# A change to a kernel

A Trainium2 kernel in Tile for eight cores. Each change is traced through the code before it is run; then its result is given, and at the end why.

## The inputs

From the reference program:

~~~python
kernel_name = 'mk_decoder_preln_d1_seqx_r4_a1b0ee'
~~~

The reference program's inputs, by name, type and shape, before any split over the cores:

~~~text
x: bfloat16 [4, 1024, 256]
ctx_1024: bfloat16 [4, 64, 256]
L0_attn_W_in: bfloat16 [256, 1024]
L0_attn_dw_kernel: bfloat16 [4, 512]
L0_attn_pw_kernel: bfloat16 [512, 512]
L0_attn_conv_bias: bfloat16 [512]
L0_attn_W_x: bfloat16 [512, 32]
L0_attn_W_dt: bfloat16 [16, 512]
L0_attn_b_dt: bfloat16 [512]
L0_attn_A_log: bfloat16 [512, 8]
L0_attn_D: bfloat16 [512]
L0_attn_W_out: bfloat16 [512, 256]
L0_xattn_Wq: bfloat16 [256, 1024]
L0_xattn_Wk: bfloat16 [256, 1024]
L0_xattn_Wv: bfloat16 [256, 1024]
L0_xattn_Wo: bfloat16 [1024, 256]
L0_xattn_bo: bfloat16 [256]
L0_ffn_wr: bfloat16 [256, 8]
L0_ffn_br: bfloat16 [8]
L0_ffn_w1: bfloat16 [8, 256, 1024]
L0_ffn_b1: bfloat16 [8, 1024]
L0_ffn_w2: bfloat16 [8, 1024, 256]
L0_ffn_b2: bfloat16 [8, 256]
~~~

## The kernel

This version passes the check below. Parts that the changes do not touch are left out, as marked.

~~~python
import concourse.bass as bass
from concourse import mybir
from concourse.libnrt import (
    PhysicalAddress,
    get_dma_mask_from_physical,
    logical_to_physical_core_id,
)
dt = mybir.dt
AF = mybir.ActivationFunctionType
OP = mybir.AluOpType
AX = mybir.AxisListType
ENG = mybir.EngineType
f32, f32r, bf16, f16, i32, u32 = dt.float32, dt.float32r, dt.bfloat16, dt.float16, dt.int32, dt.uint32
NARM = 512
NE = 8
NS = 704
NO = 3
BLK = [(0, 512), (512, 256), (768, 256)]
ROW0 = [0, 2, 3]
NB = len(BLK)
def input_shard_spec():
    b = ("core_a", "core_b")
# ... lines 23 to 32 left out
    }
def route(arm, src, dst):
    node = arm.node_id_4
    base = (arm.logical - arm.logical % 8) % 128
    ph = logical_to_physical_core_id(base + dst, node)
    me = logical_to_physical_core_id(base + src, node)
    mask = get_dma_mask_from_physical(me, ph)
    pa = PhysicalAddress.from_phys(ph, node_id=node)
    return dict(pid=pa.pnc, routing_id=pa.rid, dma_engine_mask=mask), bin(mask).count("1")
def kernel(tc, ins, outs):
# ... lines 43 to 47 left out
    ):
        xp_own = X.tile([32, 2, 512], f32, name="xp_own", offset=57344)
        xp_peer = X.tile([32, 2, 512], f32, name="xp_peer", offset=61440)
        yx = [K.tile([128, 4, ln // 2], f32r, name=f"yx{i}") for i, (_, ln) in enumerate(BLK)]
        gat = [nc.dram_tensor(f"gat_dram{i}", [8, 128, 256], bf16, kind="Internal") for i in range(4)]
        fin = K.tile([128, 4, 256], bf16, name="fin")
# ... lines 54 to 59 left out
def body(tc, nc, ins, out, K, X, cc, xp_own, xp_peer, yx, gat, fin):
    V, S, G, T, D = nc.vector, nc.scalar, nc.gpsimd, nc.tensor, nc.sync
    x, ctx = ins["x"], ins["ctx_1024"]
    Win, dw, pw = ins["L0_attn_W_in"], ins["L0_attn_dw_kernel"], ins["L0_attn_pw_kernel"]
    xb = X.tile([128, 8, 256], bf16, name="xb", offset=0)
    xv = x[0].rearrange("(t p) d -> p t d", p=128)
    winx = X.tile([128, 2, 512], bf16, name="winx", offset=4096)
    pwb = X.tile([128, 4, 256], bf16, name="pwb", offset=6144)
    dwr = X.tile([4, 512], bf16, name="dwr", offset=51200)
# ... lines 69 to 73 left out
    wxb = X.tile([128, 2, 32], bf16, name="wxb", offset=49408)
# ... lines 75 to 77 left out
    wzb = X.tile([128, 2, 256], bf16, name="wzb", offset=48128)
    D.dma_start(wzb[:], Win[:, bass.ds(half * 256 + 512, 256)].rearrange("(c p) e -> p c e", p=128))
    wdtb = X.tile([16, 256], bf16, name="wdtb", offset=50688)
    D.dma_start(wdtb[:], ins["L0_attn_W_dt"][:, :])
    vecb = K.tile([128, 3, 2], bf16, name="vecb")
    for i, n in enumerate(("L0_attn_conv_bias", "L0_attn_b_dt", "L0_attn_D")):
        D.dma_start(vecb[:, i, :], ins[n].rearrange("(c p) -> p c", p=128))
    alb = K.tile([128, 2, 8], bf16, name="alb")
    D.dma_start(alb[:], ins["L0_attn_A_log"].rearrange("(c p) n -> p c n", p=128))
    idf = K.tile([128, 128], f32, name="idf")
    G.memset(idf[:], 0.0)
    G.affine_select(out=idf[:], in_=idf[:], pattern=[[-1, 128]], compare_op=OP.not_equal, fill=1.0, base=0, channel_multiplier=1)
    idb = K.tile([128, 128], bf16, name="idb")
    S.copy(idb[:], idf[:])
    idr = K.tile([128, 128], f32r, name="idr")
    S.copy(idr[:], idf[:])
    onesr = K.tile([1, 128], bf16, name="onesr")
    V.memset(onesr[:], 1.0)
    epsb = K.tile([128, 1], f32, name="epsb")
    V.memset(epsb[:], 1e-5)
    zeros = K.tile([128, 512], bf16, name="zeros")
    V.memset(zeros[:], 0.0)
    mhalf = K.tile([128, 1], f32, name="mhalf")
    V.memset(mhalf[:], -0.5)
    xres = K.tile([128, 4, 256], bf16, name="xres")
    x2 = K.tile([128, 4, 256], f32, name="x2")
    l3b = K.tile([128, 4, 256], bf16, name="l3b")
    lg = K.tile([128, 4, 8], f32, name="lg")
    w1 = [None] * NE
    w2 = [None] * NE
    ENGS = {ENG.Activation, ENG.PE, ENG.DVE, ENG.Pool}
# ... lines 109 to 115 left out
    ):
        def sc_tile(shape, dtype=f32):
            return PC.tile(shape, dtype, name="pc", tag="pc")
        def pb_tile(shape, dtype=f32):
            return PD.tile(shape, dtype, name="pb", tag="pb")
        def pq_tile(shape, dtype=f32):
            return PM.tile(shape, dtype, name="mm", tag="mm")
        def py_tile(m, shape, dtype=f32):
            return PY.tile(shape, dtype, name=f"py{m}", tag=f"py{m}")
        turn = [0]
        def mm_tile(shape, dtype=f32):
            turn[0] += 1
            k = turn[0] % 8
            if k in (0, 2, 4):
                return pb_tile(shape, dtype)
            if k in (1, 5):
                return pq_tile(shape, dtype)
            if k == 3:
                return sc_tile(shape, dtype)
            return py_tile(0 if k == 6 else 1, shape, dtype)
        KT = X.tile([128, 8, 128], f32r, name="KT", offset=77824)
        VT = X.tile([128, 8, 128], bf16, name="VT", offset=81920)
        uT = X.tile([128, 2, 1027], f32r, name="uT", offset=28672)
        Pk = X.tile([128, 4, 4, 256], f32r, name="Pk", offset=12288)
        winT = X.tile([128, 4, 256], f32r, name="winT", offset=8192)
        Gw = X.tile([128, 2, 4, 256], f32r, name="Gw", offset=37888)
        xc, sz, delta = (
            [X.tile([128, 2, 512], dtype, name=f"{nm}{tb}", offset=o + 12288 * tb) for tb in range(2)]
            for nm, dtype, o in (("xc", f32r, 98304), ("sz", f32, 102400), ("delta", f32, 106496))
        )
        dwf = K.tile([128, 4, 4], f32, name="dwf")
        wx = X.tile([128, 2, 32], f32r, name="wx", offset=49152)
        wz = X.tile([128, 2, 256], f32r, name="wz", offset=46080)
        wdt = X.tile([16, 256], f32r, name="wdt", offset=49664)
        vec = C.tile([128, 3, 2], f32, name="vec")
        An = C.tile([128, 2, 8], f32, name="An")
        dD = C.tile([128, 2, 128], f32r, name="dD")
        bts = C.tile([128, 2, 4, 8], f32, name="bts")
        xds = C.tile([128, 2, 512], f32r, name="xds")
        hlast = C.tile([128, 2, 8, 1], f32, name="hlast")
        def pk(c, k, e):
            if e == "v":
                V.tensor_scalar(Pk[:, c, k, :], pwb[:, c, :], dwf[:, c, k : k + 1], None, op0=OP.mult)
            elif e == "s":
                S.activation(Pk[:, c, k, :], pwb[:, c, :], AF.Copy, scale=dwf[:, c, k : k + 1])
            else:
                G.tensor_scalar(Pk[:, c, k, :], pwb[:, c, :], dwf[:, c, k : k + 1], None, op0=OP.mult)
        us = {}
        def ln_rows(tb):
            st = R.tile([128, 4, 6], f32, name="st")
            mv = R.tile([128, 4, 2], f32, name="mv")
            for t in range(4):
                V.bn_stats(st[:, t, :], xb[:, tb * 4 + t, :])
                V.bn_aggr(mv[:, t, :], st[:, t, :])
            rs = R.tile([128, 4], f32, name="rs")
            S.activation(rs[:], mv[:, :, 1], AF.Sqrt, bias=epsb[:], scale=1.0)
            V.reciprocal(rs[:], rs[:])
            u = us[tb] = X.tile([128, 4, 256], f32r, name="u", bufs=2, offset=52224)
            for t in range(4):
                V.tensor_scalar(u[:, t, :], xb[:, tb * 4 + t, :], mv[:, t, 0:1], rs[:, t : t + 1], op0=OP.subtract, op1=OP.mult)
        def ln_T0(tb):
            for c in range(2):
                pt = mm_tile([128, 512])
                for t in range(4):
                    T.matmul(pt[:, t * 128 : (t + 1) * 128], us[tb][:, t, c * 128 : (c + 1) * 128], idr[:], start=True, stop=True)
                (S.copy if c else V.tensor_copy)(uT[:, c, 3 + tb * 512 : 3 + tb * 512 + 512], pt[:])
        def conv(tb, m):
            pc = mm_tile([128, 512])
            i = 0
            for c in range(2):
                for k in range(4):
                    T.matmul(pc[:], Gw[:, c, k, m * 128 : (m + 1) * 128], uT[:, c, tb * 512 + k : tb * 512 + k + 512], start=i == 0, stop=i == 7)
                    i += 1
            S.activation(xc[tb][:, m, :], pc[:], AF.Silu, bias=vec[:, 0, m : m + 1])
        def xdbl(tb):
            px = mm_tile([32, 512])
            for c in range(2):
                T.matmul(px[:], wx[:, c, :], xc[tb][:, c, :], start=c == 0, stop=c == 1)
            V.tensor_copy(xp_own[:, tb, :], px[:])
            for arm in tc.SwitchCoreId([ENG.Pool], n=NARM):
                r = arm.logical % 8
                to, n = route(arm, r, r ^ 1)
                cc.remote_dma(xp_peer[:, tb, :], xp_own[:, tb, :], remote_sem=cc.sems[tb], **to)
            cc.wait_inc(cc.sems[tb], n, acquire=[xp_peer[:, tb, :]])
        def zgate(tb, m):
            pz = mm_tile([128, 512])
            for c in range(2):
                T.matmul(pz[:], wz[:, c, m * 128 : (m + 1) * 128], uT[:, c, 3 + tb * 512 : 3 + tb * 512 + 512], start=c == 0, stop=c == 1)
            S.activation(sz[tb][:, m, :], pz[:], AF.Silu)
        def softplus(tb):
            V.tensor_add(xds[0:32, tb, :], xp_own[:, tb, :], xp_peer[:, tb, :])
            for m in range(2):
                pd = mm_tile([128, 512])
                T.matmul(pd[:], wdt[:, m * 128 : (m + 1) * 128], xds[0:16, tb, :], start=True, stop=True)
                S.activation(delta[tb][:, m, :], pd[:], AF.Softplus, bias=vec[:, 1, m : m + 1])
            pbt = mm_tile([128, 4, 8])
            for t in range(4):
                T.matmul(pbt[:, t, :], xds[:, tb, t * 128 : (t + 1) * 128], idr[:, 16:24], start=True, stop=True)
            V.tensor_copy(bts[:, tb], pbt[:])
        steps = [(b, n, m) for b in range(NB) for n in range(8) for m in range(2)]
        NK = len(steps)
        dus = {}
        bd, cbc, pbs, dAs, hs, hcs, pys, duT = {}, {}, {}, {}, {}, {}, {}, {}
        def span(b):
            t0, ln = BLK[b]
            return (t0 // 512, slice(t0 % 512, t0 % 512 + ln)), ln, ln // 128
        def do_du(b):
            (tb, ts), ln, _ = span(b)
            dus[b] = X.tile([128, 2, 512], f32r, name="du", offset=30720)
            duT[b] = X.tile([128, 4, 256], f32r, name="duT", bufs=2, offset=34816)
            for m in range(2):
                V.tensor_mul(dus[b][:, m, :ln], delta[tb][:, m, ts], xc[tb][:, m, ts].bitcast(f32))
        def do_du_T(b):
            du = dus[b]
            for t2 in range(BLK[b][1] // 256):
                pt = pq_tile([128, 512])
                for t in range(2):
                    for m in range(2):
                        o = (t2 * 2 + t) * 128
                        T.matmul(pt[:, (t * 2 + m) * 128 : (t * 2 + m + 1) * 128], du[:, m, o : o + 128], idr[:], start=True, stop=True)
                (V.tensor_copy if b == 0 and t2 else S.copy)(duT[b][:, t2 * 2 : t2 * 2 + 2, :], pt[:])
        def bcol(b, n):
            t0, ln = BLK[b]
            tb, q = divmod(t0 // 128, 4)
            return bts[:, tb, q : q + ln // 128, n : n + 1]
        def do_bd(b, n, eng):
            nt = span(b)[2]
            d = bd[b, n] = X.tile([128, 4, 128], f32r, name="bd", bufs=3, offset=0)
            if eng is S:
                for t in range(nt):
                    S.activation(d[:, t, :], idf[:], AF.Copy, scale=bcol(b, n)[:, t, :])
                return
            eng.tensor_tensor(
                d[:, :nt, :],
                idf[:].unsqueeze(1).to_broadcast([128, nt, 128]),
                bcol(b, n).to_broadcast([128, nt, 128]),
                op=OP.mult,
            )
        def do_cbc(b, n):
            t0, ln = BLK[b]
            pc = sc_tile([128, 512])
            T.matmul(pc[:, :ln], idr[:, 24 + n : 25 + n].to_broadcast([128, 128]), xds[:, t0 // 512, t0 % 512 : t0 % 512 + ln], start=True, stop=True)
            c = cbc[b, n] = X.tile([128, 512], f32, name="cbc", bufs=3, offset=43008)
            S.copy(c[:, :ln], pc[:, :ln])
        def do_dbu(k):
            b, n, m = steps[k]
            pb = pbs[k] = pb_tile([128, 512])
            for t in range(span(b)[2]):
                T.matmul(pb[:, t * 128 : (t + 1) * 128], duT[b][:, t, m * 128 : (m + 1) * 128], bd[b, n][:, t, :], start=True, stop=True)
        def do_dA(k):
            b, n, m = steps[k]
            (tb, ts), ln, _ = span(b)
            dA = dAs[k] = X.tile([128, 512], f32, name="dA", bufs=4, offset=6144)
            S.activation(dA[:, :ln], delta[tb][:, m, ts], AF.Exp, scale=An[:, m, n : n + 1])
        def do_scan(k):
            b, n, m = steps[k]
            ln = BLK[b][1]
            h = hs[k] = X.tile([128, 512], f32, name="h", bufs=4, offset=14336)
            init = 0.0 if b == 0 else hlast[:, m, n, :]
            V.tensor_tensor_scan(h[:, :ln], dAs[k][:, :ln], pbs[k][:, :ln], init, op0=OP.mult, op1=OP.add)
        def do_hc(k, eng):
            b, n, m = steps[k]
            ln = BLK[b][1]
            hc = hcs[k] = X.tile([128, 512], f32r, name="hc", bufs=4, offset=22528)
            eng.tensor_tensor(hc[:, :ln], hs[k][:, :ln], cbc[b, n][:, :ln], op=OP.mult)
            if b < NB - 1:
                eng.tensor_copy(hlast[:, m, n, :], hs[k][:, ln - 1 : ln])
        def do_acc(k):
            b, n, m = steps[k]
            ln = BLK[b][1]
            if n == 0:
                pys[b, m] = py_tile(m, [128, 512])
            T.matmul(pys[b, m][:, :ln], idr[:], hcs[k][:, :ln], start=n == 0, stop=False)
            T.matmul(pys[b, m][:, :ln], zeros[:, 0:128], zeros[:, :ln], start=False, stop=False)
        def finish(b, m):
# ... lines 291 to 293 left out
            yg = R.tile([128, 512], f32r, name="yg")
# ... lines 295 to 303 left out
            if m == 1:
                cc.wait_inc(cc.sems[6 + b], 2 * (n1 + n2), acquire=[yx[b][:]], expected_ns=3500)
        with tc.manual_schedule(engines=ENGS):
            G.memset(uT[:, :, 0:3].bitcast(f32), 0.0)
# ... lines 308 to 365 left out
        ctxb = K.tile([64, 256], bf16, name="ctxb")
        D.dma_start(ctxb[:], ctx[0])
        wkb = X.tile([128, 2, 1024], bf16, name="wkb", offset=65536)
        D.dma_start(wkb[:], ins["L0_xattn_Wk"].rearrange("(c p) e -> p c e", p=128))
        wqb = X.tile([128, 2, 1024], bf16, name="wqb", offset=69632)
        D.dma_start(wqb[:], ins["L0_xattn_Wq"].rearrange("(c p) e -> p c e", p=128))
        wvb = X.tile([128, 2, 1024], bf16, name="wvb", offset=73728)
        D.dma_start(wvb[:], ins["L0_xattn_Wv"].rearrange("(c p) e -> p c e", p=128))
        wob = X.tile([128, 8, 256], bf16, name="wob", offset=92160)
        D.dma_start(wob[:], ins["L0_xattn_Wo"].rearrange("(c p) e -> p c e", p=128))
        wo2b = X.tile([128, 4, 256], bf16, name="wo2b", offset=96256)
        D.dma_start(wo2b[:], ins["L0_attn_W_out"].rearrange("(c p) e -> p c e", p=128))
        for b, (t0, ln) in enumerate(BLK):
# ... lines 379 to 382 left out
        bob = K.tile([1, 256], bf16, name="bob")
        D.dma_start(bob[:], ins["L0_xattn_bo"].rearrange("(o e) -> o e", o=1))
        wrb = K.tile([128, 2, 8], bf16, name="wrb")
        D.dma_start(wrb[:], ins["L0_ffn_wr"].rearrange("(c p) e -> p c e", p=128))
        brb = K.tile([1, 8], bf16, name="brb")
        D.dma_start(brb[:], ins["L0_ffn_br"].rearrange("(o e) -> o e", o=1))
        b1b = K.tile([128, 1024], bf16, name="b1b")
        G.memset(b1b[:], 0.0)
        D.dma_start(b1b[0:8, :], ins["L0_ffn_b1"][:, :])
        b2b = K.tile([8, 256], bf16, name="b2b")
        D.dma_start(b2b[:], ins["L0_ffn_b2"][:, :])
        def load_w1(e):
            w1[e] = X.tile([128, 2, 1024], bf16, name=f"w1_{e}", offset=49152 + 4096 * e)
            D.dma_start(w1[e][:], ins["L0_ffn_w1"][e].rearrange("(c p) f -> p c f", p=128))
        def load_w2(e):
            w2[e] = X.tile([128, 8, 256], bf16, name=f"w2_{e}", offset=81920 + 4096 * e if e < 7 else 122880)
            D.dma_start(w2[e][:], ins["L0_ffn_w2"][e].rearrange("(k p) d -> p k d", p=128))
        for e in range(4):
            load_w1(e)
        wout = K.tile([128, 4, 256], f32r, name="wout")
        Mq = K.tile([128, 2, 1024], f32r, name="Mq")
        VW = K.tile([128, 8, 256], bf16, name="VW")
        wrr = K.tile([128, 2, 8], f32r, name="wrr")
        cT = K.tile([128, 2, 64], bf16, name="cT")
        def prep_attn():
            wqT = X.tile([128, 8, 256], f32r, name="wqT", offset=83968)
            pt = pq_tile([128, 2, 64], bf16)
            for c in range(2):
                T.transpose(pt[:, c, :], ctxb[:, c * 128 : (c + 1) * 128], idb[0:64, 0:64])
            yield
            S.copy(cT[:], pt[:])
            todo = []
            def kv(w, dst):
                pk = pq_tile([128, 8, 64])
                for j in range(8):
                    for c in range(2):
                        T.matmul(pk[:, j, :], w[:, c, j * 128 : (j + 1) * 128], cT[:, c, :], start=c == 0, stop=c == 1)
                def evac():
                    S.copy(dst[0:64, :, 0:64], pk[0:64])
                    S.copy(dst[64:128, :, 64:128], pk[64:128])
                return evac
            def qt(j2):
                pq = pq_tile([128, 2, 256], bf16)
                for j in range(2):
                    for c in range(2):
                        jj = j2 * 2 + j
                        T.transpose(pq[:, j, c * 128 : (c + 1) * 128], wqb[:, c, jj * 128 : (jj + 1) * 128], idb[:])
                return lambda: S.mul(wqT[:, j2 * 2 : j2 * 2 + 2, :], pq[:], 0.125)
            def mq(c, j2):
                pm = pq_tile([128, 512])
                for j in range(4):
                    jj = j2 * 4 + j
                    T.matmul(pm[:, j * 128 : (j + 1) * 128], wqT[:, jj, c * 128 : (c + 1) * 128], KT[:, jj, :], start=True, stop=True)
                return lambda: S.copy(Mq[:, c, j2 * 512 : (j2 + 1) * 512], pm[:])
            def vw(j2):
                pv = pq_tile([128, 2, 256])
                for j in range(2):
                    T.matmul(pv[:, j, :], VT[:, j2 * 2 + j, :], wob[:, j2 * 2 + j, :], start=True, stop=True)
                return lambda: S.copy(VW[:, j2 * 2 : j2 * 2 + 2, :], pv[:])
            work = [lambda j=j: qt(j) for j in range(2)] + [lambda: kv(wkb, KT), lambda: kv(wvb, VT)]
            work += [lambda j=j: qt(j) for j in range(2, 4)]
            work += [lambda j=j, c=c: mq(c, j) for j in range(2) for c in range(2)] + [lambda j=j: vw(j) for j in range(4)]
            last = None
            for w in work:
                nxt = w()
                if last:
                    last()
                last = nxt
                yield
            last()
            S.copy(wout[:], wo2b[:])
            S.copy(wrr[:], wrb[:])
            yield
        def rstd(src, mv, rs, st, tail):
            V.bn_stats(st[:], src)
            V.bn_aggr(mv[:], st[:])
            if tail:
                V.tensor_scalar(rs[:], mv[:, 1:2], 1e-5, None, op0=OP.add)
                G.tensor_tensor(rs[:], rs[:], mhalf[:], op=OP.pow)
                return
            S.activation(rs[:], mv[:, 1:2], AF.Ln, bias=epsb[:], scale=1.0)
            S.activation(rs[:], rs[:], AF.Exp, scale=-0.5)
        def post(tb, tk, tile):
            i = ROW0[tb] + tk
            p1 = tile([128, 256])
            for c in range(4):
                T.matmul(p1[:], yx[tb][:, c, tk * 128 : (tk + 1) * 128], wout[:, c, :], start=c == 0, stop=c == 3)
            yield
            x1 = R.tile([128, 256], f32, name="x1")
            adds[i] = V.tensor_add(x1[:], p1[:], xres[:, i, :])
            st = R.tile([128, 6], f32, name="st2")
            mv = R.tile([128, 2], f32, name="mv2")
            rs = R.tile([128, 1], f32, name="rs2")
            rstd(x1[:], mv, rs, st, tb == NB - 1)
            yield
            l2 = R.tile([128, 256], f32r, name="l2")
            V.tensor_scalar(l2[:], x1[:], mv[:, 0:1], rs[:], op0=OP.subtract, op1=OP.mult)
            pt = tile([128, 2, 128])
            for c in range(2):
                T.matmul(pt[:, c, :], l2[:, c * 128 : (c + 1) * 128], idr[:], start=True, stop=True)
            lT = R.tile([128, 2, 128], f32r, name="l2T")
            S.copy(lT[:], pt[:])
            yield
            ex = R.tile([128, 16, 64], bf16, name="ex")
            mx = R.tile([128, 16], f32, name="mx")
            su = R.tile([128, 16], f32, name="su")
            sub = R.tile([128, 16], bf16, name="sub")
            for hf in range(2):
                hh = slice(hf * 8, hf * 8 + 8)
                ps = tile([128, 8, 64])
                for c in range(2):
                    T.matmul(ps[:], lT[:, c, :], Mq[:, c, hf * 512 : (hf + 1) * 512], start=c == 0, stop=c == 1)
                yield
                V.tensor_reduce(mx[:, hh], ps[:], axis=AX.X, op=OP.max)
                sm = R.tile([128, 8, 64], f32, name="sm")
                V.tensor_tensor(sm[:], ps[:], mx[:, hh].unsqueeze(2).to_broadcast([128, 8, 64]), op=OP.subtract)
                S.activation(ex[:, hh, :], sm[:], AF.Exp)
            yield
            pa = tile([128, 8, 128], bf16)
            aT = R.tile([128, 8, 128], bf16, name="aT")
            for hf in range(2):
                hh = slice(hf * 8, hf * 8 + 8)
                V.tensor_reduce(su[:, hh], ex[:, hh, :], axis=AX.X, op=OP.add)
                with nc.allow_low_precision("softmax weights are bf16"):
                    V.reciprocal(sub[:, hh], su[:, hh])
                V.tensor_tensor(ex[:, hh, :], ex[:, hh, :], sub[:, hh].unsqueeze(2).to_broadcast([128, 8, 64]), op=OP.mult)
# ... lines 509 to 513 left out
            for j in range(8):
                T.matmul(po[:], aT[:, j, :], VW[:, j, :], start=j == 0, stop=False)
            T.matmul(po[:], onesr[:], bob[:], start=False, stop=True)
            yield
            V.tensor_add(x2[:, i, :], po[:], x1[:])
            rstd(x2[:, i, :], mv, rs, st, tb == NB - 1)
            yield
            l3 = R.tile([128, 256], f32r, name="l3")
            V.tensor_scalar(l3[:], x2[:, i, :], mv[:, 0:1], rs[:], op0=OP.subtract, op1=OP.mult)
            pt = tile([128, 2, 128])
            for c in range(2):
                T.matmul(pt[:, c, :], l3[:, c * 128 : (c + 1) * 128], idr[:], start=True, stop=True)
            l3T = R.tile([128, 2, 128], f32r, name="l3T")
            S.copy(l3T[:], pt[:])
            S.copy(l3b[:, i, :], l3[:].bitcast(f32))
            yield
            pr = tile([128, 8])
            for c in range(2):
# ... lines 532 to 536 left out
        fill = []
        def filler():
            while fill:
                try:
                    next(fill[0])
                    return
                except StopIteration:
                    fill.pop(0)
        def both(gens):
            gens = list(gens)
            while gens:
                for g in list(gens):
                    try:
                        next(g)
                    except StopIteration:
                        gens.remove(g)
                        continue
                    yield
        if True:
            fill.append(prep_attn())
            do_cbc(0, 0)
            do_du_T(0)
# ... lines 559 to 561 left out
            for k in range(NK + 2):
                if k < NK:
                    b, n, m = steps[k]
                    if m == 0 and k + 4 < NK:
                        b4, n4, _ = steps[k + 4]
                        do_bd(b4, n4, G)
                    if m == 0 and k + 2 < NK:
                        b2, n2, _ = steps[k + 2]
                        do_cbc(b2, n2)
# ... lines 571 to 578 left out
                if k >= 2:
                    do_acc(k - 2)
                    pb_, pn, pm_ = steps[k - 2]
                    if pn == 7:
                        finish(pb_, pm_)
                        if pm_ == 1 and pb_ == 0:
                            for e in range(4, 8):
                                load_w2(e)
                        if pm_ == 1 and pb_ < NB - 1:
                            fill.append(both([post(pb_, t, pq_tile) for t in range(BLK[pb_][1] // 256)]))
                if k == 15:
                    while fill:
                        filler()
                    for e in range(4):
# ... lines 593 to 595 left out
                if k >= 19:
                    filler()
            while fill:
                filler()
        moe_k = moe_consts(nc, K, b1b, idb, pq_tile)
        M = Moe(tc, nc, ins, K, X, C, cc, idr, idb, lg, l3b, x2, b2b, b1b, w1, w2, fin, gat, moe_k)
        turn = [0, 0]
        def a_tile(shape, dtype=f32):
            turn[0] += 1
            return sc_tile(shape, dtype) if turn[0] % 4 == 0 else pb_tile(shape, dtype)
        def c_tile(shape, dtype=f32):
            turn[1] += 1
            k = turn[1] % 4
            return pq_tile(shape, dtype) if k % 2 == 0 else py_tile(k // 2, shape, dtype)
        p2 = post(2, 0, a_tile)
        r0 = M.route(0, c_tile)
        for _ in range(3):
            next(r0)
        next(p2)
        next(p2)
        M.after = adds[3]
        for g in (p2, r0, M.route(1, a_tile), M.dispatch(0, c_tile), M.dispatch(1, a_tile), M.ffn(0, c_tile), M.ffn(1, a_tile)):
            for _ in g:
                pass
    for arm in tc.SwitchCoreId([ENG.SP], n=NARM):
        if arm.logical % 8 == 0:
            for blk, (t0, ln) in enumerate(BLK):
                for k in range(ln // 256):
                    D.dma_start(
                        out[:, t0 : t0 + ln, :].rearrange("b (h k p) d -> k b h (p d)", h=2, p=128)[k],
                        gat[ROW0[blk] + k][:, :, :].rearrange("(b h) p d -> b h (p d)", b=4),
                    )
def moe_consts(nc, C, b1b, idb, tile):
    V, G, T = nc.vector, nc.gpsimd, nc.tensor
    io = C.tile([128, NS], f16, name="io")
    G.iota(io[:], pattern=[[1, NS]], base=0, channel_multiplier=0, allow_small_or_imprecise_dtypes=True)
    io8 = C.tile([128, 8], f32, name="io8")
    G.iota(io8[:], pattern=[[1, 8]], base=0, channel_multiplier=0, allow_small_or_imprecise_dtypes=True)
    e64 = C.tile([128, 8], f32, name="e64")
    G.iota(e64[:], pattern=[[64, 8]], base=0, channel_multiplier=0, allow_small_or_imprecise_dtypes=True)
    iop = C.tile([128, 6], f32, name="iop")
    G.iota(iop[:], pattern=[[128, 6]], base=0, channel_multiplier=1, allow_small_or_imprecise_dtypes=True)
    ltri = C.tile([128, 128], bf16, name="ltri")
    G.memset(ltri[:], 1.0)
    G.affine_select(out=ltri[:], in_=ltri[:], pattern=[[1, 128]], compare_op=OP.is_gt, fill=0.0, base=0, channel_multiplier=-1)
    onesm = C.tile([128, 128], bf16, name="onesm")
    G.memset(onesm[:], 1.0)
    lim = C.tile([128, 8, NO], f32, name="lim")
    G.iota(lim[:], pattern=[[0, 8], [64, NO]], base=64, channel_multiplier=0, allow_small_or_imprecise_dtypes=True)
    esel = C.tile([128, 8, 64], bf16, name="esel")
    G.memset(esel[:], 1.0)
    G.affine_select(out=esel[:], in_=esel[:], pattern=[[1, 8], [0, 64]], compare_op=OP.is_equal, fill=0.0, base=0, channel_multiplier=-1)
    b1T = C.tile([128, 64], f32, name="b1T")
    pt = tile([128, 8, 8], bf16)
    for f in range(8):
        T.transpose(pt[:, f, :], b1b[0:8, f * 128 : (f + 1) * 128], idb[0:8, 0:8])
    nc.scalar.copy(b1T[:].rearrange("p (e f) -> p f e", e=8), pt[:])
    return io, io8, e64, iop, ltri, onesm, lim, esel, b1T
class Moe:
    def __init__(self, tc, nc, ins, K, X, C, cc, idr, idb, lg, l3b, x2, b2b, b1b, w1, w2, fin, gat, consts):
        self.__dict__.update(locals())
        self.b1T = consts[8]
        self.pos, self.tei, self.esel, self.wo1, self.wo2, self.PT, self.ohT, self.xs = {}, {}, {}, {}, {}, {}, {}, {}
    def route(self, tb, tile):
        nc, C, X = self.nc, self.C, self.X
        V, S, G, T, D = nc.vector, nc.scalar, nc.gpsimd, nc.tensor, nc.sync
        io, io8, e64, iop, ltri, onesm, lim, _, _ = self.consts
        t = lambda shape, dtype, name: C.tile(shape, dtype, name=f"{name}_{tb}")
        ix = t([128, 2, 8], u32, "ix8")
        mx = t([128, 2, 8], f32, "mx8")
# ... lines 666 to 702 left out
        te = t([128, NO, 8], f32, "te")
        V.tensor_tensor(te[:], incl[:].unsqueeze(1).to_broadcast([128, NO, 8]), io8[:, 0:NO].unsqueeze(2).to_broadcast([128, NO, 8]), op=OP.is_le)
        tef = t([128, NO], f32, "tef")
        V.tensor_reduce(tef[:], te[:], axis=AX.X, op=OP.add)
        V.tensor_scalar(tef[:], tef[:], 7.0, None, op0=OP.min)
        tei = self.tei[tb] = t([1, NO], i32, "tei")
        V.tensor_copy(tei[:], tef[0:1, :])
        es = self.esel[tb] = t([128, NO, 64], bf16, "es")
        V.tensor_tensor(es[:], tef[:].unsqueeze(2).to_broadcast([128, NO, 64]), iop[:, 0:1].unsqueeze(2).to_broadcast([128, NO, 64]), op=OP.is_equal)
        self.wo1[tb], self.wo2[tb] = [], []
        for o in range(NO):
            e = D.value_load(tei[0:1, o : o + 1], min_val=0, max_val=7)
            a = X.tile([128, 2, 1024], bf16, name=f"wo1_{o}", offset=4096 * o)
            da = D.dma_start(a[:], self.ins["L0_ffn_w1"][bass.ds(e, 1)].rearrange("o (c p) f -> p (o c) f", p=128))
            b = X.tile([128, 8, 256], bf16, name=f"wo2_{o}", offset=110592 + 4096 * o)
            db = D.dma_start(b[:], self.ins["L0_ffn_w2"][bass.ds(e, 1)].rearrange("o (k p) d -> p (o k) d", p=128))
            if tb == 0:
                for d in (da, db):
                    self.tc.add_manual_dep(
                        d.ins,
                        self.after.ins.name,
                        mybir.DependencyInfo(mybir.DependencyClass.Sync, mybir.DependencyReason.DATA),
                        reason="leave the queues to the exchange of the last block",
                    )
            self.wo1[tb].append(a)
            self.wo2[tb].append(b)
        yield
    def dispatch(self, tb, tile):
        nc, C, X = self.nc, self.C, self.X
        V, S, G, T, D = nc.vector, nc.scalar, nc.gpsimd, nc.tensor, nc.sync
        io, _, _, iop, _, _, _, _, _ = self.consts
        pos = self.pos[tb]
        P = X.tile([128, 2, NS], bf16, name=f"P{tb}", offset=16384 + 22528 * tb)
        for i in range(2):
            V.tensor_scalar(P[:, i, :], io[:], pos[:, i : i + 1], None, op0=OP.is_equal)
        xs = self.xs[tb] = X.tile([128, 2, NS], bf16, name=f"xs{tb}", offset=19200 + 2816 * tb)
        for n0, n1 in ((0, 512), (512, NS)):
            for d in range(2):
                pm = tile([128, n1 - n0])
                for i in range(2):
                    T.matmul(pm[:], self.l3b[:, tb * 2 + i, d * 128 : (d + 1) * 128], P[:, i, n0:n1], start=i == 0, stop=i == 1)
                (V.tensor_copy if d else S.copy)(xs[:, d, n0:n1], pm[:])
            yield
        posr = X.tile([128, 2, 128], f32r, name=f"posr{tb}", offset=41728 + 1024 * tb)
        V.tensor_copy(posr[:], pos[:].unsqueeze(2).to_broadcast([128, 2, 128]))
        pp = tile([128, 2, 128])
        for i in range(2):
            T.matmul(pp[:, i, :], posr[:, i, :], self.idr[:], start=True, stop=True)
        posb = X.tile([128, 256], f16, name=f"posb{tb}", offset=43776 + 512 * tb)
        S.copy(posb[:], pp[:].rearrange("p i t -> p (i t)"))
        PT = self.PT[tb] = X.tile([128, 6, 256], bf16, name=f"PT{tb}", offset=24832 + 3072 * tb)
        for j in range(6):
            V.tensor_scalar(PT[:, j, :], posb[:], iop[:, j : j + 1], None, op0=OP.is_equal)
        yield
    def ffn(self, tb, tile):
        nc, C, X, cc, tc = self.nc, self.C, self.X, self.cc, self.tc
        V, S, G, T, D = nc.vector, nc.scalar, nc.gpsimd, nc.tensor, nc.sync
        esel = self.consts[7]
        xs = self.xs[tb]
        ys = X.tile([128, 6, 256], bf16, name="ys", offset=30976)
        hg = {}
        def up(t):
            if t < NE:
                wa, sel = self.w1[t], esel[:, t, :]
            else:
                wa, sel = self.wo1[tb][t - NE], self.esel[tb][:, t - NE, :]
            ph = tile([128, 8, 64])
            for f in range(8):
                if tb == 0:
                    T.matmul(ph[:, f, :], self.b1b[:, f * 128 : (f + 1) * 128], sel, start=True, stop=False)
                for c in range(2):
                    T.matmul(ph[:, f, :], wa[:, c, f * 128 : (f + 1) * 128], xs[:, c, t * 64 : (t + 1) * 64], start=tb == 1 and c == 0, stop=c == 1)
            g = hg[t] = X.tile([128, 8, 64], bf16, name="hg", bufs=4, offset=34048)
            if tb == 1:
                if t < NE:
                    bias = self.b1T[:, t * 8 : (t + 1) * 8]
                else:
                    ev = V.value_load(self.tei[tb][0:1, t - NE : t - NE + 1], min_val=0, max_val=7)
                    bias = self.b1T[:, bass.ds(ev * 8, 8)]
                hb = X.tile([128, 8, 64], f32, name="hb", bufs=2, offset=44800)
                V.tensor_tensor(hb[:], ph[:], bias.unsqueeze(2).to_broadcast([128, 8, 64]), op=OP.add)
                ph = hb
            S.activation(g[:], ph[:], AF.Gelu)
        def down(j):
            py = tile([128, 256])
            n = 2 if j < 5 else 1
            for f in range(8):
                for q in range(n):
                    t = 2 * j + q
                    wb = self.w2[t] if t < NE else self.wo2[tb][t - NE]
                    T.matmul(py[q * 64 : q * 64 + 64, :], hg[t][:, f, :], wb[:, f, :], start=f == 0, stop=f == 7, tile_position=(0, q * 64))
            V.tensor_copy(ys[0 : 64 * n, j, :], py[0 : 64 * n, :])
        for j in range(7):
            if j < 6:
                up(2 * j)
                yield
                if j < 5:
                    up(2 * j + 1)
                    yield
            if j > 0:
                down(j - 1)
                yield
        for k in range(2):
            i = tb * 2 + k
            pf = tile([128, 256])
            T.matmul(pf[:], self.ohT[tb][:, k, :], self.b2b[:], start=True, stop=False)
            for j in range(6):
                n = 128 if j < 5 else 64
                T.matmul(pf[:], self.PT[tb][0:n, j, k * 128 : (k + 1) * 128], ys[0:n, j, :], start=False, stop=j == 5)
            V.tensor_add(self.fin[:, i, :], pf[:], self.x2[:, i, :])
            for arm in tc.SwitchCoreId([ENG.Pool], n=NARM):
# ... lines 814 to 816 left out
                if r == 0:
                    cc.wait_inc(cc.sems[2 + i], sum(route(arm, q, 0)[1] for q in range(8)), acquire=[self.gat[i][:, :, :]])
            yield
~~~

## The check

Each version is built for the chip and then run in the instruction-level simulator with its race detector on. The run must end, and the outputs must be finite and agree with the reference within bounds. A version can fail by a data race, a semaphore race, a deadlock, NaN or inf, wrong values, a read of memory that it has not written, or a refusal by the build. The simulator fills memory that was never written with NaN and refuses most reads of bytes that still belong to an earlier tile. Tile gives a tile its slot at its first write; tiles of one tag take their slots in the order in which the code first writes them, while other ready work may be reordered; a deadlock over slots is found when the kernel is built.

## Change 1, to the kernel above

~~~diff
--- before.py
+++ after.py
@@ -219,10 +219,17 @@
         def span(b):
             t0, ln = BLK[b]
             return (t0 // 512, slice(t0 % 512, t0 % 512 + ln)), ln, ln // 128
+        def work(b, name, dtype, bufs, offset):
+            ln = BLK[b][1]
+            return X.tile([128, ln], dtype, name=name if ln == 512 else name + "s", bufs=bufs, offset=offset)
+        def work2(b, name, bufs, offset):
+            ln = BLK[b][1]
+            return X.tile([128, 2, ln], f32r, name=name if ln == 512 else name + "s", bufs=bufs, offset=offset)
         def do_du(b):
             (tb, ts), ln, _ = span(b)
-            dus[b] = X.tile([128, 2, 512], f32r, name="du", offset=30720)
-            duT[b] = X.tile([128, 4, 256], f32r, name="duT", bufs=2, offset=34816)
+            dus[b] = work2(b, "du", 1, 30720)
+            duT[b] = work2(b, "duT", 1 if b == 0 else 2, 34816)
+            duT[b] = duT[b].rearrange("p m (t c) -> p (m t) c", c=256)
             for m in range(2):
                 V.tensor_mul(dus[b][:, m, :ln], delta[tb][:, m, ts], xc[tb][:, m, ts].bitcast(f32))
         def do_du_T(b):
@@ -240,7 +247,7 @@
             return bts[:, tb, q : q + ln // 128, n : n + 1]
         def do_bd(b, n, eng):
             nt = span(b)[2]
-            d = bd[b, n] = X.tile([128, 4, 128], f32r, name="bd", bufs=3, offset=0)
+            d = bd[b, n] = work(b, "bd", f32r, 3, 0).rearrange("p (t c) -> p t c", c=128)
             if eng is S:
                 for t in range(nt):
                     S.activation(d[:, t, :], idf[:], AF.Copy, scale=bcol(b, n)[:, t, :])
@@ -255,7 +262,7 @@
             t0, ln = BLK[b]
             pc = sc_tile([128, 512])
             T.matmul(pc[:, :ln], idr[:, 24 + n : 25 + n].to_broadcast([128, 128]), xds[:, t0 // 512, t0 % 512 : t0 % 512 + ln], start=True, stop=True)
-            c = cbc[b, n] = X.tile([128, 512], f32, name="cbc", bufs=3, offset=43008)
+            c = cbc[b, n] = work(b, "cbc", f32, 3, 43008)
             S.copy(c[:, :ln], pc[:, :ln])
         def do_dbu(k):
             b, n, m = steps[k]
@@ -265,20 +272,22 @@
         def do_dA(k):
             b, n, m = steps[k]
             (tb, ts), ln, _ = span(b)
-            dA = dAs[k] = X.tile([128, 512], f32, name="dA", bufs=4, offset=6144)
+            dA = dAs[k] = work(b, "dA", f32, 4, 6144)
             S.activation(dA[:, :ln], delta[tb][:, m, ts], AF.Exp, scale=An[:, m, n : n + 1])
         def do_scan(k):
             b, n, m = steps[k]
             ln = BLK[b][1]
-            h = hs[k] = X.tile([128, 512], f32, name="h", bufs=4, offset=14336)
+            h = hs[k] = work(b, "h", f32, 4, 14336)
             init = 0.0 if b == 0 else hlast[:, m, n, :]
             V.tensor_tensor_scan(h[:, :ln], dAs[k][:, :ln], pbs[k][:, :ln], init, op0=OP.mult, op1=OP.add)
         def do_hc(k, eng):
             b, n, m = steps[k]
             ln = BLK[b][1]
-            hc = hcs[k] = X.tile([128, 512], f32r, name="hc", bufs=4, offset=22528)
+            hc = hcs[k] = work(b, "hc", f32r, 4, 22528)
             eng.tensor_tensor(hc[:, :ln], hs[k][:, :ln], cbc[b, n][:, :ln], op=OP.mult)
-            if b < NB - 1:
+            if b == 1:
+                S.copy(hlast[:, m, n, :], hs[k][:, ln - 1 : ln])
+            elif b == 0:
                 eng.tensor_copy(hlast[:, m, n, :], hs[k][:, ln - 1 : ln])
         def do_acc(k):
             b, n, m = steps[k]
@@ -462,6 +471,13 @@
                 return
             S.activation(rs[:], mv[:, 1:2], AF.Ln, bias=epsb[:], scale=1.0)
             S.activation(rs[:], rs[:], AF.Exp, scale=-0.5)
+        def normalize(dst, src, mv, rs, tail):
+            if tail:
+                V.tensor_scalar(dst, src, mv[:, 0:1], rs[:], op0=OP.subtract, op1=OP.mult)
+            else:
+                nb = R.tile([128, 1], f32, name="nb")
+                V.scalar_tensor_tensor(nb[:], mv[:, 0:1], -1.0, rs[:], op0=OP.mult, op1=OP.mult)
+                S.activation(dst, src, AF.Identity, bias=nb[:], scale=rs[:])
         def post(tb, tk, tile):
             i = ROW0[tb] + tk
             p1 = tile([128, 256])
@@ -476,7 +492,7 @@
             rstd(x1[:], mv, rs, st, tb == NB - 1)
             yield
             l2 = R.tile([128, 256], f32r, name="l2")
-            V.tensor_scalar(l2[:], x1[:], mv[:, 0:1], rs[:], op0=OP.subtract, op1=OP.mult)
+            normalize(l2[:], x1[:], mv, rs, tb == NB - 1)
             pt = tile([128, 2, 128])
             for c in range(2):
                 T.matmul(pt[:, c, :], l2[:, c * 128 : (c + 1) * 128], idr[:], start=True, stop=True)
@@ -484,7 +500,7 @@
             S.copy(lT[:], pt[:])
             yield
             ex = R.tile([128, 16, 64], bf16, name="ex")
-            mx = R.tile([128, 16], f32, name="mx")
+            mx = R.tile([128, 16], f32r, name="mx")
             su = R.tile([128, 16], f32, name="su")
             sub = R.tile([128, 16], bf16, name="sub")
             for hf in range(2):
@@ -493,10 +509,15 @@
                 for c in range(2):
                     T.matmul(ps[:], lT[:, c, :], Mq[:, c, hf * 512 : (hf + 1) * 512], start=c == 0, stop=c == 1)
                 yield
-                V.tensor_reduce(mx[:, hh], ps[:], axis=AX.X, op=OP.max)
-                sm = R.tile([128, 8, 64], f32, name="sm")
-                V.tensor_tensor(sm[:], ps[:], mx[:, hh].unsqueeze(2).to_broadcast([128, 8, 64]), op=OP.subtract)
-                S.activation(ex[:, hh, :], sm[:], AF.Exp)
+                with nc.allow_low_precision("the max is only a shift"):
+                    V.tensor_reduce(mx[:, hh], ps[:], axis=AX.X, op=OP.max)
+                pm = sc_tile([8, 128])
+                T.matmul(pm[:], mx[:, hh], idr[:], start=True, stop=True)
+                nm = R.tile([8, 128], f32r, name="nm")
+                S.mul(nm[:], pm[:], -1.0)
+                T.matmul(ps[:], nm[:], idr[0:8, 0:8].unsqueeze(2).to_broadcast([8, 8, 64]), start=False, stop=True, skip_group_check=True)
+                yield
+                S.activation(ex[:, hh, :], ps[:], AF.Exp)
             yield
             pa = tile([128, 8, 128], bf16)
             aT = R.tile([128, 8, 128], bf16, name="aT")
@@ -519,7 +540,7 @@
             rstd(x2[:, i, :], mv, rs, st, tb == NB - 1)
             yield
             l3 = R.tile([128, 256], f32r, name="l3")
-            V.tensor_scalar(l3[:], x2[:, i, :], mv[:, 0:1], rs[:], op0=OP.subtract, op1=OP.mult)
+            normalize(l3[:], x2[:, i, :], mv, rs, tb == NB - 1)
             pt = tile([128, 2, 128])
             for c in range(2):
                 T.matmul(pt[:, c, :], l3[:, c * 128 : (c + 1) * 128], idr[:], start=True, stop=True)
@@ -552,6 +573,14 @@
                         gens.remove(g)
                         continue
                     yield
+        moe_k = moe_consts(nc, K, b1b, idb, pq_tile)
+        M = Moe(tc, nc, ins, K, X, C, R, cc, idr, idb, lg, l3b, x2, b2b, b1b, w1, w2, fin, gat, moe_k)
+        def first_half(t):
+            for _ in both([post(0, 0, t), post(0, 1, t)]):
+                yield
+            for g in (M.route(0, t), M.dispatch(0, t), M.up0(t)):
+                for _ in g:
+                    yield
         if True:
             fill.append(prep_attn())
             do_cbc(0, 0)
@@ -564,7 +593,7 @@
                     b, n, m = steps[k]
                     if m == 0 and k + 4 < NK:
                         b4, n4, _ = steps[k + 4]
-                        do_bd(b4, n4, G)
+                        do_bd(b4, n4, S if b4 and n4 % 2 else G)
                     if m == 0 and k + 2 < NK:
                         b2, n2, _ = steps[k + 2]
                         do_cbc(b2, n2)
@@ -585,7 +614,10 @@
                             for e in range(4, 8):
                                 load_w2(e)
                         if pm_ == 1 and pb_ < NB - 1:
-                            fill.append(both([post(pb_, t, pq_tile) for t in range(BLK[pb_][1] // 256)]))
+                            if pb_ == 0:
+                                fill.append(first_half(pq_tile))
+                            else:
+                                fill[:] = [both(fill + [post(pb_, 0, pq_tile)])]
                 if k == 15:
                     while fill:
                         filler()
@@ -597,8 +629,6 @@
                     filler()
             while fill:
                 filler()
-        moe_k = moe_consts(nc, K, b1b, idb, pq_tile)
-        M = Moe(tc, nc, ins, K, X, C, cc, idr, idb, lg, l3b, x2, b2b, b1b, w1, w2, fin, gat, moe_k)
         turn = [0, 0]
         def a_tile(shape, dtype=f32):
             turn[0] += 1
@@ -608,13 +638,14 @@
             k = turn[1] % 4
             return pq_tile(shape, dtype) if k % 2 == 0 else py_tile(k // 2, shape, dtype)
         p2 = post(2, 0, a_tile)
-        r0 = M.route(0, c_tile)
-        for _ in range(3):
-            next(r0)
         next(p2)
         next(p2)
         M.after = adds[3]
-        for g in (p2, r0, M.route(1, a_tile), M.dispatch(0, c_tile), M.dispatch(1, a_tile), M.ffn(0, c_tile), M.ffn(1, a_tile)):
+        M.fetch(0)
+        def route1():
+            yield from M.route(1, a_tile)
+            M.fetch(1)
+        for g in (p2, route1(), M.dispatch(1, a_tile), M.ffn(0, c_tile), M.ffn(1, a_tile)):
             for _ in g:
                 pass
     for arm in tc.SwitchCoreId([ENG.SP], n=NARM):
@@ -652,7 +683,7 @@
     nc.scalar.copy(b1T[:].rearrange("p (e f) -> p f e", e=8), pt[:])
     return io, io8, e64, iop, ltri, onesm, lim, esel, b1T
 class Moe:
-    def __init__(self, tc, nc, ins, K, X, C, cc, idr, idb, lg, l3b, x2, b2b, b1b, w1, w2, fin, gat, consts):
+    def __init__(self, tc, nc, ins, K, X, C, R, cc, idr, idb, lg, l3b, x2, b2b, b1b, w1, w2, fin, gat, consts):
         self.__dict__.update(locals())
         self.b1T = consts[8]
         self.pos, self.tei, self.esel, self.wo1, self.wo2, self.PT, self.ohT, self.xs = {}, {}, {}, {}, {}, {}, {}, {}
@@ -707,12 +738,14 @@
         V.tensor_scalar(tef[:], tef[:], 7.0, None, op0=OP.min)
         tei = self.tei[tb] = t([1, NO], i32, "tei")
         V.tensor_copy(tei[:], tef[0:1, :])
-        es = self.esel[tb] = t([128, NO, 64], bf16, "es")
-        V.tensor_tensor(es[:], tef[:].unsqueeze(2).to_broadcast([128, NO, 64]), iop[:, 0:1].unsqueeze(2).to_broadcast([128, NO, 64]), op=OP.is_equal)
+        yield
+    def fetch(self, tb):
+        nc, X, D = self.nc, self.X, self.nc.sync
+        tei = self.tei[tb]
         self.wo1[tb], self.wo2[tb] = [], []
         for o in range(NO):
             e = D.value_load(tei[0:1, o : o + 1], min_val=0, max_val=7)
-            a = X.tile([128, 2, 1024], bf16, name=f"wo1_{o}", offset=4096 * o)
+            a = X.tile([128, 2, 1024], bf16, name=f"wo1_{o}", offset=(6144, 14336, 22528)[o])
             da = D.dma_start(a[:], self.ins["L0_ffn_w1"][bass.ds(e, 1)].rearrange("o (c p) f -> p (o c) f", p=128))
             b = X.tile([128, 8, 256], bf16, name=f"wo2_{o}", offset=110592 + 4096 * o)
             db = D.dma_start(b[:], self.ins["L0_ffn_w2"][bass.ds(e, 1)].rearrange("o (k p) d -> p (o k) d", p=128))
@@ -726,16 +759,15 @@
                     )
             self.wo1[tb].append(a)
             self.wo2[tb].append(b)
-        yield
     def dispatch(self, tb, tile):
         nc, C, X = self.nc, self.C, self.X
         V, S, G, T, D = nc.vector, nc.scalar, nc.gpsimd, nc.tensor, nc.sync
         io, _, _, iop, _, _, _, _, _ = self.consts
         pos = self.pos[tb]
-        P = X.tile([128, 2, NS], bf16, name=f"P{tb}", offset=16384 + 22528 * tb)
+        P = X.tile([128, 2, NS], bf16, name=f"P{tb}", offset=43008 if tb else 3072)
         for i in range(2):
             V.tensor_scalar(P[:, i, :], io[:], pos[:, i : i + 1], None, op0=OP.is_equal)
-        xs = self.xs[tb] = X.tile([128, 2, NS], bf16, name=f"xs{tb}", offset=19200 + 2816 * tb)
+        xs = self.xs[tb] = X.tile([128, 2, NS], bf16, name=f"xs{tb}", offset=46080)
         for n0, n1 in ((0, 512), (512, NS)):
             for d in range(2):
                 pm = tile([128, n1 - n0])
@@ -743,46 +775,52 @@
                     T.matmul(pm[:], self.l3b[:, tb * 2 + i, d * 128 : (d + 1) * 128], P[:, i, n0:n1], start=i == 0, stop=i == 1)
                 (V.tensor_copy if d else S.copy)(xs[:, d, n0:n1], pm[:])
             yield
-        posr = X.tile([128, 2, 128], f32r, name=f"posr{tb}", offset=41728 + 1024 * tb)
+        posr = X.tile([128, 2, 128], f32r, name=f"posr{tb}", offset=30720 if tb else 32768)
         V.tensor_copy(posr[:], pos[:].unsqueeze(2).to_broadcast([128, 2, 128]))
         pp = tile([128, 2, 128])
         for i in range(2):
             T.matmul(pp[:, i, :], posr[:, i, :], self.idr[:], start=True, stop=True)
-        posb = X.tile([128, 256], f16, name=f"posb{tb}", offset=43776 + 512 * tb)
+        posb = X.tile([128, 256], f16, name=f"posb{tb}", offset=31744 if tb else 33792)
         S.copy(posb[:], pp[:].rearrange("p i t -> p (i t)"))
-        PT = self.PT[tb] = X.tile([128, 6, 256], bf16, name=f"PT{tb}", offset=24832 + 3072 * tb)
+        PT = self.PT[tb] = X.tile([128, 6, 256], bf16, name=f"PT{tb}", offset=3072 if tb else 38912)
         for j in range(6):
             V.tensor_scalar(PT[:, j, :], posb[:], iop[:, j : j + 1], None, op0=OP.is_equal)
         yield
+    def up0(self, tile):
+        nc, X = self.nc, self.X
+        self.hp = [X.tile([128, 4, 8, 64], bf16, name=f"hp{g}", offset=(18432, 26624)[g]) for g in range(2)]
+        for t in range(NE):
+            wa, sel = self.w1[t], self.consts[7][:, t, :]
+            ph = tile([128, 8, 64])
+            for f in range(8):
+                nc.tensor.matmul(ph[:, f, :], self.b1b[:, f * 128 : (f + 1) * 128], sel, start=True, stop=False)
+                for c in range(2):
+                    nc.tensor.matmul(ph[:, f, :], wa[:, c, f * 128 : (f + 1) * 128], self.xs[0][:, c, t * 64 : (t + 1) * 64], start=False, stop=c == 1)
+            nc.scalar.copy(self.hp[t // 4][:, t % 4], ph[:])
+            yield
+    def gelu0(self, g):
+        self.nc.scalar.activation(self.hp[g][:], self.hp[g][:], AF.Gelu)
     def ffn(self, tb, tile):
         nc, C, X, cc, tc = self.nc, self.C, self.X, self.cc, self.tc
         V, S, G, T, D = nc.vector, nc.scalar, nc.gpsimd, nc.tensor, nc.sync
-        esel = self.consts[7]
-        xs = self.xs[tb]
-        ys = X.tile([128, 6, 256], bf16, name="ys", offset=30976)
+        ys = X.tile([128, 6, 256], bf16, name=f"ys{tb}", offset=0)
         hg = {}
         def up(t):
+            xs = self.xs[tb]
             if t < NE:
-                wa, sel = self.w1[t], esel[:, t, :]
+                wa, bias = self.w1[t], self.b1T[:, t * 8 : (t + 1) * 8]
             else:
-                wa, sel = self.wo1[tb][t - NE], self.esel[tb][:, t - NE, :]
+                wa = self.wo1[tb][t - NE]
+                ev = V.value_load(self.tei[tb][0:1, t - NE : t - NE + 1], min_val=0, max_val=7)
+                bias = self.b1T[:, bass.ds(ev * 8, 8)]
             ph = tile([128, 8, 64])
             for f in range(8):
-                if tb == 0:
-                    T.matmul(ph[:, f, :], self.b1b[:, f * 128 : (f + 1) * 128], sel, start=True, stop=False)
                 for c in range(2):
-                    T.matmul(ph[:, f, :], wa[:, c, f * 128 : (f + 1) * 128], xs[:, c, t * 64 : (t + 1) * 64], start=tb == 1 and c == 0, stop=c == 1)
-            g = hg[t] = X.tile([128, 8, 64], bf16, name="hg", bufs=4, offset=34048)
-            if tb == 1:
-                if t < NE:
-                    bias = self.b1T[:, t * 8 : (t + 1) * 8]
-                else:
-                    ev = V.value_load(self.tei[tb][0:1, t - NE : t - NE + 1], min_val=0, max_val=7)
-                    bias = self.b1T[:, bass.ds(ev * 8, 8)]
-                hb = X.tile([128, 8, 64], f32, name="hb", bufs=2, offset=44800)
-                V.tensor_tensor(hb[:], ph[:], bias.unsqueeze(2).to_broadcast([128, 8, 64]), op=OP.add)
-                ph = hb
-            S.activation(g[:], ph[:], AF.Gelu)
+                    T.matmul(ph[:, f, :], wa[:, c, f * 128 : (f + 1) * 128], xs[:, c, t * 64 : (t + 1) * 64], start=c == 0, stop=c == 1)
+            hb = self.R.tile([128, 8, 64], f32, name="hb")
+            V.tensor_tensor(hb[:], ph[:], bias.unsqueeze(2).to_broadcast([128, 8, 64]), op=OP.add)
+            hg[t] = X.tile([128, 8, 64], bf16, name="hg", bufs=4, offset=34816)
+            S.activation(hg[t][:], hb[:], AF.Gelu)
         def down(j):
             py = tile([128, 256])
             n = 2 if j < 5 else 1
@@ -792,16 +830,29 @@
                     wb = self.w2[t] if t < NE else self.wo2[tb][t - NE]
                     T.matmul(py[q * 64 : q * 64 + 64, :], hg[t][:, f, :], wb[:, f, :], start=f == 0, stop=f == 7, tile_position=(0, q * 64))
             V.tensor_copy(ys[0 : 64 * n, j, :], py[0 : 64 * n, :])
-        for j in range(7):
-            if j < 6:
-                up(2 * j)
+        if tb == 0:
+            for g in range(2):
+                self.gelu0(g)
+                for t in range(4 * g, 4 * g + 4):
+                    hg[t] = self.hp[g][:, t % 4]
+            yield
+            for j in range(6):
+                if j > 3:
+                    for t in range(2 * j, min(2 * j + 2, NE + NO)):
+                        up(t)
+                down(j)
                 yield
-                if j < 5:
-                    up(2 * j + 1)
+        else:
+            for j in range(7):
+                if j < 6:
+                    up(2 * j)
                     yield
-            if j > 0:
-                down(j - 1)
-                yield
+                    if j < 5:
+                        up(2 * j + 1)
+                        yield
+                if j > 0:
+                    down(j - 1)
+                    yield
         for k in range(2):
             i = tb * 2 + k
             pf = tile([128, 256])
~~~

### Trace

1. Hunks in order.
 - `work`/`work2`: blocks 1 and 2 (ln 256) get half-size tiles under new names (`dus`, `duTs`, `bds`, `cbcs`, `dAs`, `hs`, `hcs`) at the old offsets. `duT` of block 0 goes to one buffer.
 - `do_hc`: `hlast` of block 1 is written by ScalarE.
 - `normalize`: for tb 0 and 1, an `Identity` activation with `nb`.
 - `post`: `mx` becomes f32r; the max is subtracted on TensorE through `pm = sc_tile([8, 128])` (tag `pc`), `nm`, and a matmul accumulating into `ps`.
 - `first_half`: two posts, route 0, dispatch 0 and `up0` now run as filler on `pq_tile`. Odd `bd` of later blocks go to ScalarE.
 - Tail: `p2` alone first, `fetch` split from `route`, order p2, route1, dispatch 1, ffn 0, ffn 1.
 - `Moe`: new offsets for `wo1`, `P`, `xs`, `posr`, `posb`, `PT`, `ys`, `hg`; `hp` is new; biases of overflow experts come from `b1T`.

2. Shapes of the half tiles. `work2(0, ...)` is [128, 2, 512]; `p m (t c) -> p (m t) c` with c=256 gives 4 rows of 256. Block 1 gives 2 rows. `do_dbu` reads `duT[b][:, t, ...]` for t < ln // 128, that is 4 and 2. `bd` rearranged with c=128 has 4 or 2 rows. Indices fit.

3. Bytes, per partition, while blocks 1 and 2 run. `bds` 0–3072, `dAs` 6144–10240, `hs` 14336–18432, `hcs` 22528–26624, `dus` 30720–32768, `duTs` 34816–38912, `cbcs` 43008–46080. `P0` is 2·704·2 = 2816 at 3072, ending 5888. `posr0` 32768–33792, `posb0` to 34304, `PT0` 38912–41984, `xs0` 46080–48896, below `w1_0` at 49152. `hp0` 18432–22528, `hp1` 26624–30720. These avoid the live half tiles; block 0's larger tiles under them have readers earlier in the code.

4. Does `xs1`, also at 46080, overwrite `xs0`? `dispatch(1)` is coded before `ffn(0)`, whose `up(8)` to `up(10)` still read `self.xs[0]`. The first write of `xs1` must wait for those matmuls. `ffn(0)` takes its PSUM from `c_tile` (pq, py) and `dispatch(1)` from `a_tile` (pc, pb), so the readers need nothing of `dispatch(1)`. With other ready work allowed to move ahead this resolves; under strict code order on ScalarE it would block, since the `gelu0` calls stand behind the `S.copy` into `xs`. Left as a possible second fault.

5. New operands. `S.activation(dst, src, AF.Identity, bias=nb[:], scale=rs[:])` computes rs·x − mean·rs, the same value; [128,1] pointers for scale and bias are what the Trainium skill's ScalarE page allows. `nb` is written by VectorE just before. The `hlast` copy reads `hs[k]` column 255, and `do_scan` of block 2 reads the result.

6. The accumulate onto `ps`. The group for `ps` runs start, stop over two `c`; then `nm` [8,128] against the broadcast [8,8,64] adds −max with start=False. `ps` is 8·64·4 = 2048 bytes, a whole bank. The Trainium skill's PSUM page says the written bits stay set until the next clearing matmul in that bank and that `last_mm` has no effect, so the addition lands. A rounded f32r max only shifts every score of a head alike, and the sum divides it out. Values are sound.

7. Which slots do `ps` and `pm` hold together? In one trip of `hf`: `ps = tile(...)` is written; `pm = sc_tile([8, 128])` is written by `T.matmul(pm[:], mx[:, hh], idr[:], ...)`; `S.mul(nm[:], pm[:], -1.0)`; then the matmul into `ps`; then `S.activation(ex[:, hh, :], ps[:], AF.Exp)`. So `ps` is live across the whole life of `pm`. For tb 0 and 1 `tile` is `pq_tile`, tag `mm`, while `pm` is tag `pc`: different tags. There `pm` alternates with `do_cbc`, whose `pc` is freed by its `S.copy`.

8. For tb = 2, `tile` is `a_tile`, starting from `turn = [0, 0]`. Count: `p1` makes turn 1, so pb. `rstd` takes none. `pt` makes turn 2, pb. `ps` at hf 0 makes turn 3, pb; its `pm` calls `sc_tile` directly and does not advance the turn. `ps` at hf 1 makes turn 4: `turn[0] % 4 == 0` selects `sc_tile`. Then `pm = sc_tile([8, 128])` asks for the same tag `pc` while `ps` holds one of its slots. Does anything else advance `turn[0]` first? `route1` and `dispatch(1)` use `a_tile`, but they are generators started only after `p2` is exhausted; the two early `next(p2)` take just turn 1. So the count stands.

9. How many slots has `pc`? The pool lines (109 to 115) are left out. Printed evidence: `mm_tile` spreads eight turns as pb 3, pq 2, pc 1, py0 1, py1 1, and the Trainium skill's PSUM page gives eight banks per partition, one 2 KiB bank per [128,512] f32 tile. `a_tile` spreads four turns as pb 3, pc 1, and `c_tile` as pq 2, py0 1, py1 1. Both match a split of 3+2+1+1+1 = 8, so `pc` most likely has one slot. This is an inference, strong but not printed.

10. With one slot: `pm` cannot be first written until `ps` is released. `ps` is released after its `Exp`, which follows the matmul into `ps`, which reads `nm`, which reads `pm`. The cycle is pm → release of ps → nm → pm. No reordering helps, because every edge is data or slot. In the code before, `sm` was an SBUF tile from `R`, so hf 1 needed only the one `pc` tile.

11. The remaining places. `ys0` and `ys1` share 0–3072, with `ffn(1)` writing after `ffn(0)`'s last readers in code. `PT1` at 3072–6144 covers `P0`, whose readers end in `dispatch(0)`. `wo1` at 6144, 14336 and 22528 covers `dAs`, `hs`, `hcs`, dead after block 2; the second fetch waits for `ffn(0)`. `hg` 34816–38912 covers `duTs`. `fill + [post(...)]` is evaluated before the assignment to `fill[:]`, so the first half is kept. `b1T` is built by `moe_consts`, now earlier, from `b1b`, which its DMA has filled. No earlier fault appears.

12. Forecast by rank. First stands the second `ps` of the last block's post, held in `pc` while its own `pm` waits for `pc`: independent of schedule once `pc` has one slot, and found when slots are given at the build. Second, only possible, is `xs1` over `xs0`. A pass would need `pc` to have two banks, which the eight-bank split argues against. A deadlock is expected.

Verdict before the run: it deadlocks (chance of passing: 7 in 100).

### Result

The version deadlocked.

~~~text
concourse.bass_interp.DeadlockException: Deadlock detected!
Tile pc_9271 (needed by I-9272, InstMatmult from kernel.py::515) is waiting for a slot of tag 'pc' (without tag= or offset=, a tile's tag is its name) of pool 'psc' (bufs=1); all of that tag's slots are held by pc_9267.
If the tiles on a line above must be live at the same time, raise bufs= for their tag or give some of them another tag.
Core 0, ins I-9274, InstActivation from kernel.py::517 deadlocked waiting for instruction I-9272, InstMatmult from kernel.py::515 to complete in instruction I-9274
Core 0, ins I-9275, InstMatmult from kernel.py::518 deadlocked waiting for instruction I-9274, InstActivation from kernel.py::517 to complete in instruction I-9275
Core 0, ins I-9276, InstActivation from kernel.py::520 deadlocked waiting for instruction I-9275, InstMatmult from kernel.py::518 to complete in instruction I-9276
Core 0, ins I-9287, InstTensorReduce from kernel.py::526 deadlocked waiting for instruction I-9276, InstActivation from kernel.py::520 to complete in instruction I-9287
Core 0, ins I-9288, InstReciprocal from kernel.py::528 deadlocked waiting for instruction I-9287, InstTensorReduce from kernel.py::526 to complete in instruction I-9288
Core 0, ins I-9289, InstTensorTensor from kernel.py::529 deadlocked waiting for instruction I-9288, InstReciprocal from kernel.py::528 to complete in instruction I-9289
Core 0, ins I-9289, InstTensorTensor from kernel.py::529 deadlocked waiting for instruction I-9276, InstActivation from kernel.py::520 to complete in instruction I-9289
Core 0, ins I-9289, InstTensorTensor from kernel.py::529 deadlocked waiting for instruction I-9287, InstTensorReduce from kernel.py::526 to complete in instruction I-9289
Core 0, ins I-9290, InstMatmult from kernel.py::531 deadlocked waiting for instruction I-9289, InstTensorTensor from kernel.py::529 to complete in instruction I-9290
Core 0, ins I-9291, InstMatmult from kernels/kernel.p
~~~

## Trying a fix

Steps 8 to 10 found this fault. pc_9271 is `pm` at hf 1 of the last block, first written by I-9272; pc_9267, the only holder, is that trip's `ps` at turn 4. `bufs=1` confirms the one slot, and I-9274 to I-9276 are the `nm`, subtraction and `Exp` steps.

~~~diff
--- before.py
+++ after.py
@@ -512,5 +512,5 @@
                 with nc.allow_low_precision("the max is only a shift"):
                     V.tensor_reduce(mx[:, hh], ps[:], axis=AX.X, op=OP.max)
-                pm = sc_tile([8, 128])
+                pm = (pq_tile if tb == NB - 1 else sc_tile)([8, 128])
                 T.matmul(pm[:], mx[:, hh], idr[:], start=True, stop=True)
                 nm = R.tile([8, 128], f32r, name="nm")
~~~

In the last block `ps` comes from `pb` or `pc`, and `pm` now from `mm`, so no tile waits for its own release. The filler work on `mm` has ended in code by then, and `ffn(0)` takes `mm` only later. Blocks 0 and 1 keep `ps` in `mm` and `pm` in `pc`. No PSUM space is added. The main risk is `xs1` over `xs0`, which needs `ffn(0)` to move ahead of `dispatch(1)`; values of the new operands are also untested. Chance of passing: 69 in 100.

The patched version passed the check.

The pass confirms that the one-slot cycle is gone and that `xs1` over `xs0` did not block this build. It does not show which order the scheduler chose; the patched version was not run on a chip. The patch cures the fault and keeps all of change 1. In the last block `pm` moves from `pc` to `mm`. Taking that `pm` from `pb_tile` would be another place to mend, untried.

## Why change 1 failed

The deciding rule comes from the message: a tag with `bufs=1` cannot hold two tiles that must be live together, in whatever order the ready work is taken. Before the change the same `a_tile` was safe, because `sm` was an SBUF tile from `R`, so a `ps` that fell on `pc` needed no second `pc` tile before its last read.

On a chip. The build stops while the instructions are being ordered, so no program exists and nothing reaches a chip.

The trace in hindsight. Step 8 decided it, by counting `a_tile` to turn 4, and step 10 closed the cycle. Step 9 inferred one slot for `pc`, since the pool lines are left out; the message prints `bufs=1`. The doubt in step 4 was that `xs1` shares offset 46080 with `xs0` while `dispatch(1)` is coded before `ffn(0)`. The patched version keeps that offset and order and passes, so it did not block there.

To carry over. When a change adds a temporary from a fixed PSUM tag between the write and the last read of a tile drawn from a rotating allocator, count the allocator's turns for each caller and check whether a tag can be asked for more tiles that must be live together than it has slots, as here two on a tag with one slot.
